# A change to a kernel

A Trainium2 kernel in Tile for eight cores. Each change is traced through the code before it is run; then its result is given, and at the end why.

## The inputs

From the reference program:

~~~python
kernel_name = 'mk_xattn_seq_d2_seqx_r8_f164f6'
~~~

The reference program's inputs, by name, type and shape, before any split over the cores:

~~~text
x: bfloat16 [8, 256, 160]
ctx_768: bfloat16 [8, 512, 96]
L0_xattn_n1_g: bfloat16 [160]
L0_xattn_n1_b: bfloat16 [160]
L0_xattn_q1: bfloat16 [160, 160]
L0_xattn_k1: bfloat16 [160, 160]
L0_xattn_v1: bfloat16 [160, 160]
L0_xattn_o1_w: bfloat16 [160, 160]
L0_xattn_o1_b: bfloat16 [160]
L0_xattn_n2_g: bfloat16 [160]
L0_xattn_n2_b: bfloat16 [160]
L0_xattn_q2: bfloat16 [160, 160]
L0_xattn_k2: bfloat16 [96, 160]
L0_xattn_v2: bfloat16 [96, 160]
L0_xattn_o2_w: bfloat16 [160, 160]
L0_xattn_o2_b: bfloat16 [160]
L0_xattn_n3_g: bfloat16 [160]
L0_xattn_n3_b: bfloat16 [160]
L0_xattn_ff_w1: bfloat16 [160, 1280]
L0_xattn_ff_b1: bfloat16 [1280]
L0_xattn_ff_w2: bfloat16 [640, 160]
L0_xattn_ff_b2: bfloat16 [160]
L1_xattn_Wq: bfloat16 [160, 160]
L1_xattn_Wk: bfloat16 [96, 160]
L1_xattn_Wv: bfloat16 [96, 160]
L1_xattn_Wq_ca: bfloat16 [4, 160]
L1_xattn_Wk_ca: bfloat16 [96, 160]
L1_xattn_Wv_ca: bfloat16 [96, 160]
L1_xattn_Wout: bfloat16 [160, 160]
L1_xattn_b_out: bfloat16 [160]
~~~

## The kernel

This version passes the check below. Lines that stand in the diff are not repeated here, as marked.

~~~python
from concourse import mybir
import concourse.bass as bass
BF = mybir.dt.bfloat16
F32 = mybir.dt.float32
I32 = mybir.dt.int32
ACTF = mybir.ActivationFunctionType
ALU = mybir.AluOpType
AX = mybir.AxisListType
def input_shard_spec():
    b = ("core_a", "core_b", "hbm")
    return {"x": (b, None, None), "ctx_768": (b, None, None)}
def kernel(tc, ins, outs):
    nc = tc.nc
    out = outs[0]
    L0 = lambda n: ins["L0_xattn_" + n]
# ... lines 16 to 21 stand in the diff
        tc.psum_pool(name="scp", bufs=2) as scp,
        tc.psum_pool(name="avp", bufs=1) as avp,
        tc.psum_pool(name="msp", bufs=1) as msp,
    ):
        def T(name, shape, dt=BF):
# ... lines 27 to 93 stand in the diff
        G.iota(pid[:], pattern=[[0, 1]], base=0, channel_multiplier=1)
        lid = T("lidx", [128, 4], I32)
        G.iota(lid[:], pattern=[[1, 4]], base=0, channel_multiplier=0)
        pl = T("plh", [128, 1], I32)
        V.tensor_scalar(pl[:], pid[:], 31, 3, ALU.bitwise_and, ALU.logical_shift_right)
        plf = T("plf", [128, 1], F32)
# ... lines 100 to 186 stand in the diff
            units += [(4, jt, jt % 4, 1) for jt in range(njt)]
            def smat(u, o):
# ... lines 189 to 203 stand in the diff
            V.reciprocal(rl[:], a3[:, :, d])
# ... lines 205 to 288 stand in the diff
                        pattern=[[80, 2], [-20, 8]], channel_multiplier=1)
# ... lines 290 to 295 stand in the diff
        qcn = T("qcn", [96, 8, 32])
        qcT = T("qcT", [128, 2, 96])
        wqT = T("wqT", [80, 2, 160])
        kb = T("kb", [80, 2, 8, 4])
# ... lines 300 to 366 stand in the diff
            V.tensor_tensor(x3[hf][:], ps[:], x2[hf][:], ALU.add)
            cols = slice(128 * hf, 128 * hf + 128)
            pt = MS([128, 2, 128], BF)
# ... lines 370 to 402 stand in the diff
            qcm = T("qcm", [128, 2, 96])
            V.tensor_copy(qcm[:], pt[:])
# ... lines 405 to 420 stand in the diff
                        for jt in range(2):
                            c = 96 * (2 * blk + jt)
                            mm(av[0:96, 21 * h:21 * h + 21], p[:, s, c:c + 96], xg[:, jt, h, 0:21],
                               start=first, stop=True, skip_group_check=True)
                            first = False
            c1 = norm(av, 8, 20, "ca", 96)
            pt = MS([80, 2, 96], BF)
            transp80(c1, pt, 96)
            c1T = T("c1T", [80, 2, 96])
            V.tensor_copy(c1T[:], pt[:])
            ps = MS([96, 8, 4])
            for k in range(2):
                mm(ps[:].rearrange("p h t -> p (h t)"), c1T[:, k, :], Mt[:, k, :], start=(k == 0), stop=(k == 1))
            mx = T("mx", [96, 8], F32)
            V.tensor_reduce(mx[:], ps[:], AX.X, ALU.max)
# ... lines 436 to 442 stand in the diff
            V.reciprocal(rsm[:], sm[:])
# ... lines 444 to 487 stand in the diff
~~~

## The check

Each version is built for the chip and then run in the instruction-level simulator with its race detector on. The run must end, and the outputs must be finite and agree with the reference within bounds. A version can fail by a data race, a semaphore race, a deadlock, NaN or inf, wrong values, a read of memory that it has not written, or a refusal by the build. The simulator fills memory that was never written with NaN and refuses most reads of bytes that still belong to an earlier tile. Tile gives a tile its slot at its first write; tiles of one tag take their slots in the order in which the code first writes them, while other ready work may be reordered; a deadlock over slots is found when the kernel is built.

## Change 1, to the kernel above

~~~diff
--- before.py
+++ after.py
@@ -16,6 +16,9 @@
     L1 = lambda n: ins["L1_xattn_" + n]
     S8 = 8.0 ** -0.5
     S20 = 20.0 ** -0.5
+    G = nc.gpsimd
+    V = nc.vector
+    A = nc.scalar
     with (
         tc.tile_pool(name="sb", bufs=1) as sb,
         tc.tile_pool(name="pp", bufs=4) as pp,
@@ -27,67 +30,64 @@
             return sb.tile(shape, dt, name=name)
         def MS(shape, dt=F32):
             return msp.tile(shape, dt, name="ms")
-        x = T("x", [128, 2, 160])
-        nc.sync.dma_start(out=x[:], in_=ins["x"][0].rearrange("(h p) d -> p h d", p=128))
-        ctx = T("ctx", [128, 4, 96])
-        nc.scalar.dma_start(out=ctx[:], in_=ins["ctx_768"][0].rearrange("(h p) d -> p h d", p=128))
+        def SC():
+            return scp.tile([128, 3, 512], F32, name="sc")
+        def mm(o, l, r, start=True, stop=True, **kw):
+            nc.tensor.matmul(o, l, r, start=start, stop=stop, **kw)
         def wload(eng, name, src, bias=None):
             t = T(name, [81 if bias is not None else 80, 2, src.shape[1]])
             eng.dma_start(out=t[0:80], in_=src.rearrange("(k p) n -> p k n", p=80))
             if bias is not None:
                 eng.dma_start(out=t[80:81, 1, :], in_=bias.rearrange("(o n) -> o n", o=1))
             return t
-        def vload(eng, name, src):
-            t = T(name + "_b", [80, 2])
+        def gbload(eng, n):
+            t = T(n + "gb_b", [80, 2, 2])
             with nc.allow_non_contiguous_dma(reason="tiny"):
-                eng.dma_start(out=t[:], in_=src.rearrange("(k p) -> p k", p=80))
-            f = T(name, [80, 2], F32)
-            nc.gpsimd.tensor_copy(f[:], t[:])
-            return f
-        q1 = wload(nc.sync, "q1", L0("q1"))
-        k1 = wload(nc.scalar, "k1", L0("k1"))
-        n1g = vload(nc.sync, "n1g", L0("n1_g"))
-        n1b = vload(nc.sync, "n1b", L0("n1_b"))
-        v1 = wload(nc.sync, "v1", L0("v1"))
+                eng.dma_start(out=t[:, 0, :], in_=L0(n + "_g").rearrange("(k p) -> p k", p=80))
+                eng.dma_start(out=t[:, 1, :], in_=L0(n + "_b").rearrange("(k p) -> p k", p=80))
+            return t, T(n + "gb", [80, 2, 2], F32)
+        SP = nc.sync
+        x = T("x", [128, 2, 160])
+        SP.dma_start(out=x[:], in_=ins["x"][0].rearrange("(p h) d -> p h d", h=2))
+        ctx = T("ctx", [128, 4, 96])
+        A.dma_start(out=ctx[:], in_=ins["ctx_768"][0].rearrange("(p t) d -> p t d", t=4))
         k2 = T("k2", [96, 160])
-        nc.scalar.dma_start(out=k2[:], in_=L0("k2")[:, :])
+        A.dma_start(out=k2[:], in_=L0("k2")[:, :])
+        gb1b, gb1 = gbload(SP, "n1")
+        k1 = wload(SP, "k1", L0("k1"))
+        q1 = wload(SP, "q1", L0("q1"))
         v2 = T("v2", [96, 160])
-        nc.scalar.dma_start(out=v2[:], in_=L0("v2")[:, :])
-        o1 = wload(nc.sync, "o1", L0("o1_w"), L0("o1_b"))
-        n2g = vload(nc.sync, "n2g", L0("n2_g"))
-        n2b = vload(nc.sync, "n2b", L0("n2_b"))
-        q2 = wload(nc.sync, "q2", L0("q2"))
+        A.dma_start(out=v2[:], in_=L0("v2")[:, :])
+        v1 = wload(SP, "v1", L0("v1"))
+        o1 = wload(SP, "o1", L0("o1_w"), L0("o1_b"))
+        gb2b, gb2 = gbload(SP, "n2")
+        q2 = wload(SP, "q2", L0("q2"))
         wk = T("wk", [96, 160])
-        nc.sync.dma_start(out=wk[:], in_=L1("Wk")[:, :])
+        SP.dma_start(out=wk[:], in_=L1("Wk")[:, :])
         wv = T("wv", [96, 160])
-        nc.sync.dma_start(out=wv[:], in_=L1("Wv")[:, :])
-        o2 = wload(nc.sync, "o2", L0("o2_w"), L0("o2_b"))
-        n3g = vload(nc.sync, "n3g", L0("n3_g"))
-        n3b = vload(nc.sync, "n3b", L0("n3_b"))
-        w1 = wload(nc.sync, "w1", L0("ff_w1"), L0("ff_b1"))
+        SP.dma_start(out=wv[:], in_=L1("Wv")[:, :])
+        wq = wload(SP, "wq", L1("Wq"))
+        ca = T("ca", [4, 96])
+        SP.dma_start(out=ca[:], in_=ins["ctx_768"][0, 508:512, :])
+        wqca = T("wqca", [4, 160])
+        SP.dma_start(out=wqca[:], in_=L1("Wq_ca")[:, :])
+        wkca = T("wkca", [96, 160])
+        SP.dma_start(out=wkca[:], in_=L1("Wk_ca")[:, :])
+        wvca = T("wvca", [96, 160])
+        SP.dma_start(out=wvca[:], in_=L1("Wv_ca")[:, :])
+        wo = wload(SP, "wo", L1("Wout"), L1("b_out"))
+        o2 = wload(SP, "o2", L0("o2_w"), L0("o2_b"))
+        gb3b, gb3 = gbload(SP, "n3")
+        w1 = wload(SP, "w1", L0("ff_w1"), L0("ff_b1"))
         w2 = T("w2", [128, 5, 160])
-        nc.sync.dma_start(out=w2[:], in_=L0("ff_w2").rearrange("(k p) n -> p k n", p=128))
+        SP.dma_start(out=w2[:], in_=L0("ff_w2").rearrange("(k p) n -> p k n", p=128))
         b2z = T("b2z", [81, 160])
-        nc.gpsimd.memset(b2z[:], 0.0)
-        nc.sync.dma_start(out=b2z[80:81, :], in_=L0("ff_b2").rearrange("(o n) -> o n", o=1))
-        wq = wload(nc.sync, "wq", L1("Wq"))
-        ca = T("ca", [4, 96])
-        nc.sync.dma_start(out=ca[:], in_=ins["ctx_768"][0, 508:512, :])
-        wqca = T("wqca", [4, 160])
-        nc.sync.dma_start(out=wqca[:], in_=L1("Wq_ca")[:, :])
-        wkca = T("wkca", [96, 160])
-        nc.sync.dma_start(out=wkca[:], in_=L1("Wk_ca")[:, :])
-        wvca = T("wvca", [96, 160])
-        nc.sync.dma_start(out=wvca[:], in_=L1("Wv_ca")[:, :])
-        wo = wload(nc.sync, "wo", L1("Wout"), L1("b_out"))
-        G = nc.gpsimd
-        V = nc.vector
         nhalf = T("nhalf", [128, 1], F32)
         V.memset(nhalf[:], -0.5)
         warm = T("warm", [128, 1], F32)
-        nc.scalar.activation(warm[:], nhalf[:], ACTF.Exp)
+        A.activation(warm[:], nhalf[:], ACTF.Exp)
         ident = T("ident", [128, 128])
-        V.memset(ident[:], 0.0)
+        G.memset(ident[:], 0.0)
         G.affine_select(out=ident[:], in_=ident[:], compare_op=ALU.not_equal, fill=1.0, base=0,
                         pattern=[[-1, 128]], channel_multiplier=1)
         pid = T("pidx", [128, 1], I32)
@@ -100,87 +100,129 @@
         V.tensor_copy(plf[:], pl[:])
         mask = T("mask", [128, 4], F32)
         V.tensor_scalar(mask[:], lid[:], plf[:, 0:1], None, ALU.is_equal)
-        def mm(o, l, r, start=True, stop=True, **kw):
-            nc.tensor.matmul(o, l, r, start=start, stop=stop, **kw)
-        def layernorm(xin, n):
+        def ln_stats(xin, n):
             st = T("st" + n, [128, 6], F32)
             mv = T("mv" + n, [128, 2], F32)
-            ve = T("ve" + n, [128, 1], F32)
             rs = T("rs" + n, [128, 1], F32)
-            xn = T("xn" + n, [128, 160])
             V.bn_stats(st[:], xin)
             V.bn_aggr(mv[:], st[:])
-            V.tensor_scalar(ve[:], mv[:, 1:2], 1e-5, None, ALU.add)
-            G.tensor_tensor(rs[:], ve[:], nhalf[:], ALU.pow)
+            V.tensor_scalar(rs[:], mv[:, 1:2], 1e-5, None, ALU.add)
+            G.tensor_tensor(rs[:], rs[:], nhalf[:], ALU.pow)
+            return mv, rs
+        def ln_norm(xin, n, mv, rs):
+            xn = T("xn" + n, [128, 160])
             V.tensor_scalar(xn[:], xin, mv[:, 0:1], rs[:, 0:1], ALU.subtract, ALU.mult)
             return xn
         def transp80(src, pt, ident_n=128):
             for k in range(2):
                 nc.tensor.transpose(pt[:, k, :], src[:, 80 * k:80 * k + 80], ident[:ident_n, :ident_n])
-        def ln_T(xin, n, g, b, hT, cols):
-            xn = layernorm(xin, n)
+        def ln_evac(pt, gb, hT, cols, split):
+            for k in range(2):
+                if k == 1 and split:
+                    A.activation(hT[0:80, k, cols], pt[0:80, k, 0:128], ACTF.Identity, bias=gb[:, 1, k:k + 1], scale=gb[:, 0, k:k + 1])
+                else:
+                    V.tensor_scalar(hT[0:80, k, cols], pt[0:80, k, 0:128], gb[:, 0, k:k + 1], gb[:, 1, k:k + 1], ALU.mult, ALU.add)
+        def ln_T(xin, n, gb, hT, cols, split):
+            mv, rs = ln_stats(xin, n)
+            xn = ln_norm(xin, n, mv, rs)
             pt = MS([80, 2, 128], BF)
             transp80(xn, pt)
-            for k in range(2):
-                V.tensor_scalar(hT[0:80, k, cols], pt[:, k, :], g[:, k:k + 1], b[:, k:k + 1], ALU.mult, ALU.add)
-        def projT(dst_ps, w, c0, c1, hT, cols):
-            for k in range(2):
-                mm(dst_ps, w[0:80, k, c0:c1], hT[0:80, k, cols], start=(k == 0), stop=(k == 1))
+            ln_evac(pt, gb, hT, cols, split)
+        reps = {}
         def rep(w, name):
             r = T(name, [80, 2, 4, 32])
             G.tensor_copy(r[:], w[0:80, :, None, 128:160].to_broadcast([80, 2, 4, 32]))
-            return r
-        q1r = rep(q1, "q1r")
-        k1r = rep(k1, "k1r")
-        h1T = T("h1T", [80, 2, 256])
-        for hf in range(2):
-            ln_T(x[:, hf, :], "1%d" % hf, n1g, n1b, h1T, slice(128 * hf, 128 * hf + 128))
-        allc = slice(0, 256)
+            reps[id(w)] = r
+        def wblk(w, k, blk):
+            if blk == 0:
+                return w[0:80, k, 0:128]
+            return reps[id(w)][:, k].rearrange("p a b -> p (a b)")
+        def projT(ps, w, blk, hT, cols):
+            for k in range(2):
+                mm(ps, wblk(w, k, blk), hT[0:80, k, cols], start=(k == 0), stop=(k == 1))
         def qmask(ps, dst):
-            V.tensor_tensor(dst, ps.to_broadcast([128, 4, 128]) if False else ps[:, None, :].to_broadcast([128, 4, 128]),
+            V.tensor_tensor(dst, ps[:, None, :].to_broadcast([128, 4, 128]),
                             mask[:, :, None].to_broadcast([128, 4, 128]), ALU.mult)
-        def qproj(w, wr, hT, cols, qm):
-            for blk in range(2):
-                ps = MS([128, 128])
-                for k in range(2):
-                    mm(ps[:], (w[0:80, k, 0:128] if blk == 0 else wr[:, k, :, :].rearrange("p a b -> p (a b)")),
-                       hT[0:80, k, cols], start=(k == 0), stop=(k == 1))
-                qmask(ps[:], qm[:, blk, :, :])
-        kT1 = T("kT1", [128, 2, 256])
-        for blk in range(2):
-            ps = MS([128, 256])
-            for k in range(2):
-                mm(ps[:], (k1[0:80, k, 0:128] if blk == 0 else k1r[:, k, :, :].rearrange("p a b -> p (a b)")),
-                   h1T[:, k, :], start=(k == 0), stop=(k == 1))
-            nc.scalar.copy(kT1[:, blk, :], ps[:])
-        qm1 = []
-        for hf in range(2):
-            qm = T("qm1%d" % hf, [128, 2, 4, 128])
-            qproj(q1, q1r, h1T, slice(128 * hf, 128 * hf + 128), qm)
-            qm1.append(qm)
+        ctxT = T("ctxT", [96, 512])
+        kT2 = T("kT2", [128, 2, 512])
+        va2 = T("va2", [128, 4, 20, 9])
+        V.memset(va2[:, :, :, 8:9], 1.0)
         va1 = T("va1", [128, 2, 20, 9])
         V.memset(va1[:, :, :, 8:9], 1.0)
-        ps = MS([128, 2, 160])
+        h1T = T("h1T", [80, 2, 256])
+        kT1 = T("kT1", [128, 2, 256])
+        qm1 = [T("qm1%d" % hf, [128, 2, 4, 128]) for hf in range(2)]
+        V.tensor_copy(gb1[:], gb1b[:])
+        stats = [ln_stats(x[:, hf, :], "1%d" % hf) for hf in range(2)]
+        k2r = T("k2r", [96, 4, 32])
+        G.tensor_copy(k2r[:], k2[:, None, 128:160].to_broadcast([96, 4, 32]))
+        rep(k1, "k1r")
+        rep(q1, "q1r")
+        u0 = SC()
+        pt = avp.tile([96, 512], BF, name="av")
+        for t in range(4):
+            nc.tensor.transpose(pt[:, 128 * t:128 * t + 128], ctx[:, t, :], ident[:])
+        A.copy(ctxT[:], pt[:])
+        pts = [MS([80, 2, 128], BF), avp.tile([80, 2, 128], BF, name="av")]
+        for hf in range(2):
+            xn = ln_norm(x[:, hf, :], "1%d" % hf, *stats[hf])
+            transp80(xn, pts[hf])
+            ln_evac(pts[hf], gb1, h1T, slice(128 * hf, 128 * hf + 128), True)
+        for blk in range(2):
+            mm(u0[:, blk, :], k2[:, 0:128] if blk == 0 else k2r[:].rearrange("p a b -> p (a b)"), ctxT[:])
+        A.copy(kT2[:], u0[:, 0:2, :])
+        u1 = SC()
+        projT(u1[:, 1, 0:128], q1, 0, h1T, slice(0, 128))
+        for blk in range(2):
+            projT(u1[:, 2 * blk, 0:256], k1, blk, h1T, slice(0, 256))
+        qmask(u1[:, 1, 0:128], qm1[0][:, 0])
+        for blk in range(2):
+            A.copy(kT1[:, blk, :], u1[:, 2 * blk, 0:256])
+        u2 = SC()
         for jt in range(2):
             for k in range(2):
-                mm(ps[:, jt, :], h1T[:, k, 128 * jt:128 * jt + 128], v1[0:80, k, :], start=(k == 0), stop=(k == 1))
-        for jt in range(2):
-            V.tensor_copy(va1[:, jt, :, 0:8], ps[:, jt, :].rearrange("p (h d) -> p h d", d=8))
-        def attention(units, smat, nav, avmat, scale, n):
-            av = avp.tile([128, 512], F32, name="av")
-            groups = [units[i:i + 3] for i in range(0, len(units), 3)]
-            first = [True]
-            for gi, us in enumerate(groups):
-                sc = scp.tile([128, 3, 512], F32, name="sc")
-                for s, u in enumerate(us):
-                    smat(u, sc[:, s, :])
+                mm(u2[:, 2, 160 * jt:160 * jt + 160], h1T[:, k, 128 * jt:128 * jt + 128], v1[0:80, k, :], start=(k == 0), stop=(k == 1))
+        for t in range(4):
+            mm(u2[:, t // 2, 160 * (t % 2):160 * (t % 2) + 160], ctxT[:, 128 * t:128 * t + 128], v2[:])
+        A.copy(va1[:, :, :, 0:8], u2[:, 2, 0:320].rearrange("p (t h d) -> p t h d", t=2, d=8))
+        for c in range(2):
+            A.copy(va2[:, 2 * c:2 * c + 2, :, 0:8], u2[:, c, 0:320].rearrange("p (t h d) -> p t h d", t=2, d=8))
+        for hf, blk in ((0, 1), (1, 0), (1, 1)):
+            ps = MS([128, 128])
+            projT(ps[:], q1, blk, h1T, slice(128 * hf, 128 * hf + 128))
+            qmask(ps[:], qm1[hf][:, blk])
+        V.tensor_copy(gb2[:], gb2b[:])
+        V.tensor_copy(gb3[:], gb3b[:])
+        class Att:
+            def __init__(self, units, smat, avmat, scale, fin):
+                self.units, self.smat, self.avmat, self.scale, self.fin = units, smat, avmat, scale, fin
+                self.av, self.first = None, True
+        def stream(atts):
+            groups = []
+            for a in atts:
+                gs = [a.units[i:i + 3] for i in range(0, len(a.units), 3)]
+                groups += [(a, us, i == len(gs) - 1) for i, us in enumerate(gs)]
+            scs = {}
+            def S(g):
+                if g < len(groups):
+                    a, us, _ = groups[g]
+                    scs[g] = SC()
+                    for s, u in enumerate(us):
+                        a.smat(u, scs[g][:, s, :])
+            S(0)
+            S(1)
+            for g, (a, us, last) in enumerate(groups):
                 p = pp.tile([128, 3, 512], BF, name="p")
                 m = len(us)
-                nc.scalar.activation(p[:, 0:m, :], sc[:, 0:m, :], ACTF.Exp, scale=scale)
+                A.activation(p[:, 0:m, :], scs[g][:, 0:m, :], ACTF.Exp, scale=a.scale)
+                S(g + 2)
+                if a.av is None:
+                    a.av = avp.tile([128, 512], F32, name="av")
                 for s, u in enumerate(us):
-                    avmat(u, p[:, s, :], av, first)
-            return av
-        def attn8(qm, kT, va, njt, n):
+                    a.avmat(u, p[:, s, :], a)
+                if last:
+                    a.fin(a.av)
+        def attn8(qm, kT, va, njt, fin):
             units = []
             for kk in range(njt):
                 units += [(rg, kk, rg, 0) for rg in range(4)]
@@ -189,15 +231,14 @@
                 g, jt, rg, blk = u
                 r = slice(32 * rg, 32 * rg + 32)
                 mm(o, kT[r, blk, 128 * jt:128 * jt + 128], qm[r, blk, :, :].rearrange("p a b -> p (a b)"))
-            def avmat(u, p, av, first):
+            def avmat(u, p, a):
                 g, jt, rg, blk = u
                 for lh in range(4):
                     h = 4 * g + lh
-                    mm(av[:, 9 * h:9 * h + 9], p[:, 128 * lh:128 * lh + 128], va[:, jt, h, :],
-                       start=first[0], stop=True, skip_group_check=True)
-                    first[0] = False
-            av = attention(units, smat, 180, avmat, S8, n)
-            return norm(av, 20, 8, n)
+                    mm(a.av[:, 9 * h:9 * h + 9], p[:, 128 * lh:128 * lh + 128], va[:, jt, h, :],
+                       start=a.first, stop=True, skip_group_check=True)
+                    a.first = False
+            return Att(units, smat, avmat, S8, fin)
         def norm(av, H, d, n, P=128):
             a3 = av[:P, 0:H * (d + 1)].rearrange("p (h e) -> p h e", e=d + 1)
             rl = T("rl" + n, [P, H], F32)
@@ -205,84 +246,78 @@
             o = T("on" + n, [P, H, d])
             V.tensor_tensor(o[:], a3[:, :, 0:d], rl[:, :, None].to_broadcast([P, H, d]), ALU.mult)
             return o[:].rearrange("p h e -> p (h e)")
-        def oproj(o, w, n, res, xo):
+        oTs = {}
+        for n in ("10", "11", "20", "21", "30", "31"):
+            oTs[n] = T("oT" + n, [81, 2, 128])
+            G.memset(oTs[n][64:81, 1, :], 1.0)
+        def otrans(o, n):
             pt = MS([80, 2, 128], BF)
             transp80(o, pt)
-            oT = T("oT" + n, [81, 2, 128])
-            G.memset(oT[64:81, 1, :], 1.0)
-            V.tensor_copy(oT[0:80], pt[:])
+            V.tensor_copy(oTs[n][0:80], pt[:])
+            return oTs[n]
+        def oproj(o, w, n, res, xo):
+            oT = otrans(o, n)
             ps = MS([128, 160])
             mm(ps[:], oT[0:80, 0, :], w[0:80, 0, :], True, False)
             mm(ps[:], oT[0:81, 1, :], w[0:81, 1, :], False, True)
-            if xo is not None:
-                V.tensor_tensor(xo, ps[:], res, ALU.add)
-            return ps
+            V.tensor_tensor(xo, ps[:], res, ALU.add)
+        x1 = [T("x1%d" % h, [128, 160], F32) for h in range(2)]
+        x2 = [T("x2%d" % h, [128, 160], F32) for h in range(2)]
+        x3 = [T("x3%d" % h, [128, 160], F32) for h in range(2)]
+        h2T = [T("h2T%d" % h, [80, 2, 128]) for h in range(2)]
+        qm2 = [T("qm2%d" % h, [128, 2, 4, 128]) for h in range(2)]
+        h3T = [T("h3T%d" % h, [81, 2, 128]) for h in range(2)]
+        for h in range(2):
+            G.memset(h3T[h][64:81, 1, :], 1.0)
+        hc = slice(0, 128)
+        rep(q2, "q2r")
+        def chain1(hf):
+            def f(av):
+                n = "1%d" % hf
+                oproj(norm(av, 20, 8, n), o1, n, x[:, hf, :], x1[hf][:])
+                ln_T(x1[hf][:], "2%d" % hf, gb2, h2T[hf], hc, False)
+                for blk in range(2):
+                    ps = MS([128, 128])
+                    projT(ps[:], q2, blk, h2T[hf], hc)
+                    qmask(ps[:], qm2[hf][:, blk])
+            return f
+        stream([attn8(qm1[hf], kT1, va1, 2, chain1(hf)) for hf in range(2)])
+        G.memset(b2z[:], 0.0)
+        SP.dma_start(out=b2z[80:81, :], in_=L0("ff_b2").rearrange("(o n) -> o n", o=1))
         def gap20(w, name, rows):
             g = T(name, [rows, 8, 32])
             G.memset(g[:], 0.0)
             G.tensor_copy(g[:, :, 0:20], w[:].rearrange("p (h d) -> p h d", d=20))
             return g[:].rearrange("p h e -> p (h e)")
-        ctxT = T("ctxT", [96, 512])
-        kT2 = T("kT2", [128, 2, 512])
-        va2 = T("va2", [128, 4, 20, 9])
         kT3 = T("kT3", [128, 2, 512])
         va3 = T("va3", [128, 4, 8, 21])
-        def ctx_side2():
-            pt = MS([96, 512], BF)
-            for t in range(4):
-                nc.tensor.transpose(pt[:, 128 * t:128 * t + 128], ctx[:, t, :], ident[:])
-            V.tensor_copy(ctxT[:], pt[:])
-            k2r = T("k2r", [96, 4, 32])
-            G.tensor_copy(k2r[:], k2[:, None, 128:160].to_broadcast([96, 4, 32]))
-            for blk in range(2):
-                ps = MS([128, 512])
-                mm(ps[:], k2[:, 0:128] if blk == 0 else k2r[:].rearrange("p a b -> p (a b)"), ctxT[:])
-                V.tensor_copy(kT2[:, blk, :], ps[:])
-            V.memset(va2[:, :, :, 8:9], 1.0)
-            for t in range(4):
-                ps = MS([128, 160])
-                mm(ps[:], ctxT[:, 128 * t:128 * t + 128], v2[:])
-                V.tensor_copy(va2[:, t, :, 0:8], ps[:].rearrange("p (h d) -> p h d", d=8))
-        def ctx_side3():
-            wkg = gap20(wk, "wkg", 96)
-            for blk in range(2):
-                ps = MS([128, 512])
-                mm(ps[:], wkg[:, 128 * blk:128 * blk + 128], ctxT[:])
-                V.tensor_copy(kT3[:, blk, :], ps[:])
-            V.memset(va3[:, :, :, 20:21], 1.0)
-            for t in range(4):
-                ps = MS([128, 160])
-                mm(ps[:], ctxT[:, 128 * t:128 * t + 128], wv[:])
-                V.tensor_copy(va3[:, t, :, 0:20], ps[:].rearrange("p (h d) -> p h d", d=20))
-        x1 = [T("x1%d" % h, [128, 160], F32) for h in range(2)]
-        x2 = [T("x2%d" % h, [128, 160], F32) for h in range(2)]
-        x3 = [T("x3%d" % h, [128, 160], F32) for h in range(2)]
-        q2r = rep(q2, "q2r")
-        h2T = [T("h2T%d" % h, [80, 2, 128]) for h in range(2)]
-        qm2 = [T("qm2%d" % h, [128, 2, 4, 128]) for h in range(2)]
-        hc = slice(0, 128)
-        def chain1(hf, o):
-            n = "1%d" % hf
-            oproj(o, o1, n, x[:, hf, :], x1[hf][:])
-            ln_T(x1[hf][:], "2%d" % hf, n2g, n2b, h2T[hf], hc)
-            qproj(q2, q2r, h2T[hf], hc, qm2[hf])
-        on1 = [None, None]
-        on1[0] = attn8(qm1[0], kT1, va1, 2, "10")
-        chain1(0, on1[0])
-        ctx_side2()
-        on1[1] = attn8(qm1[1], kT1, va1, 2, "11")
-        chain1(1, on1[1])
+        V.memset(va3[:, :, :, 20:21], 1.0)
+        wkg = gap20(wk, "wkg", 96)
+        u = SC()
+        for blk in range(2):
+            mm(u[:, blk, :], wkg[:, 128 * blk:128 * blk + 128], ctxT[:])
+        A.copy(kT3[:], u[:, 0:2, :])
+        for t in range(3):
+            mm(u[:, 2, 160 * t:160 * t + 160], ctxT[:, 128 * t:128 * t + 128], wv[:])
+        A.copy(va3[:, 0:3, :, 0:20], u[:, 2, 0:480].rearrange("p (t h d) -> p t h d", t=3, d=20))
+        def chain2(hf):
+            def f(av):
+                n = "2%d" % hf
+                oproj(norm(av, 20, 8, n), o2, n, x1[hf][:], x2[hf][:])
+                ln_T(x2[hf][:], "3%d" % hf, gb3, h3T[hf], hc, hf == 1)
+            return f
+        stream([attn8(qm2[hf], kT2, va2, 4, chain2(hf)) for hf in range(2)])
         sel = T("sel", [80, 4, 32])
         G.memset(sel[:], 0.0)
         G.affine_select(out=sel[:], in_=sel[:], compare_op=ALU.not_equal, fill=1.0, base=0,
                         pattern=[[-20, 4], [-1, 32]], channel_multiplier=1)
         G.memset(sel[:, :, 20:32], 0.0)
-        E = T("E", [96, 256])
+        E = T("E", [96, 2, 128])
         G.memset(E[:], 1.0)
         G.affine_select(out=E[:], in_=E[:], compare_op=ALU.is_ge, fill=0.0, base=0,
-                        pattern=[[95, 256]], channel_multiplier=-255)
+                        pattern=[[95, 2], [190, 128]], channel_multiplier=-255)
         G.affine_select(out=E[:], in_=E[:], compare_op=ALU.is_ge, fill=0.0, base=254,
-                        pattern=[[-95, 256]], channel_multiplier=255)
+                        pattern=[[-95, 2], [-190, 128]], channel_multiplier=255)
         hmask = T("hmask", [80, 2, 8])
         G.memset(hmask[:], 1.0)
         G.affine_select(out=hmask[:], in_=hmask[:], compare_op=ALU.is_ge, fill=0.0, base=0,
@@ -290,6 +325,7 @@
         G.affine_select(out=hmask[:], in_=hmask[:], compare_op=ALU.is_ge, fill=0.0, base=19,
                         pattern=[[-80, 2], [20, 8]], channel_multiplier=-1)
         wqg = T("wqg", [128, 2, 8, 32])
+        G.memset(wqg[:], 0.0)
         xg = T("xg", [128, 2, 8, 32])
         G.memset(xg[:], 0.0)
         G.memset(xg[:, :, :, 20:21], 1.0)
@@ -300,67 +336,62 @@
         vb = T("vb", [80, 2, 8, 4])
         Mt = T("Mt", [80, 2, 32])
         Nt = T("Nt", [32, 160])
-        def setup3():
-            G.memset(wqg[:], 0.0)
-            for blk in range(2):
-                ps = MS([128, 160])
-                mm(ps[:], sel[:].rearrange("p a b -> p (a b)"), wq[:, blk, :])
-                V.tensor_copy(wqg[:, blk, :, 0:20], ps[:].rearrange("p (h d) -> p h d", d=20))
-            wqcag = gap20(wqca, "wqcag", 4)
-            ps = MS([96, 256])
-            mm(ps[:], ca[:], wqcag)
-            V.tensor_scalar(qcn[:].rearrange("p h e -> p (h e)"), ps[:], S20, None, ALU.mult)
-            pt = MS([128, 2, 96], BF)
-            for blk in range(2):
-                nc.tensor.transpose(pt[:, blk, :], qcn[:, 4 * blk:4 * blk + 4, :].rearrange("p h e -> p (h e)"), ident[:96, :96])
-            V.tensor_copy(qcT[:], pt[:])
-            pt = MS([80, 2, 160], BF)
+        wqcag = gap20(wqca, "wqcag", 4)
+        caT = ctxT[:].rearrange("p (t j) -> p t j", j=128)[:, :, 127]
+        def ff1(hf):
+            sc = SC()
+            for o, f in ((0, 5), (1, 6), (2, 7), (3, 8), (4, 9), (5, 4), (8, 0), (9, 1), (10, 2), (11, 3)):
+                d = sc[:, o // 4, 128 * (o % 4):128 * (o % 4) + 128]
+                mm(d, w1[0:80, 0, 128 * f:128 * f + 128], h3T[hf][0:80, 0, :], True, False)
+                mm(d, w1[0:81, 1, 128 * f:128 * f + 128], h3T[hf][0:81, 1, :], False, True)
+            return sc
+        ge = [T("ge%d" % h, [128, 640]) for h in range(2)]
+        ff = [T("ff%d" % h, [128, 640]) for h in range(2)]
+        def ffact(hf, sc):
+            A.activation(ge[hf][:], sc[:].rearrange("p a b -> p (a b)")[:, 0:640], ACTF.Gelu)
+            V.tensor_tensor(ff[hf][:, 0:512], sc[:, 2, :], ge[hf][:, 0:512], ALU.mult)
+            V.tensor_tensor(ff[hf][:, 512:640], sc[:, 1, 128:256], ge[hf][:, 512:640], ALU.mult)
+        scA = ff1(0)
+        u = SC()
+        for blk in range(2):
+            mm(u[:, 0, 160 * blk:160 * blk + 160], sel[:].rearrange("p a b -> p (a b)"), wq[:, blk, :])
+        mm(u[:, 0, 320:480], ctxT[:, 384:512], wv[:])
+        A.copy(wqg[:, :, :, 0:20], u[:, 0, 0:320].rearrange("p (b h d) -> p b h d", b=2, d=20))
+        A.copy(va3[:, 3, :, 0:20], u[:, 0, 320:480].rearrange("p (h d) -> p h d", d=20))
+        mm(u[0:96, 1, 0:256], ca[:], wqcag)
+        for i, w in enumerate((wkca, wvca)):
+            for k in range(2):
+                mm(u[0:80, 1, 256 + 8 * i + 4 * k:260 + 8 * i + 4 * k], w[:, 80 * k:80 * k + 80], caT)
+        A.mul(qcn[:].rearrange("p h e -> p (h e)"), u[0:96, 1, 0:256], S20)
+        for i, dst in enumerate((kb, vb)):
+            V.tensor_tensor(dst[:], u[0:80, 1, 256 + 8 * i:264 + 8 * i].rearrange("p (k t) -> p k t", k=2)[:, :, None, :].to_broadcast([80, 2, 8, 4]),
+                            hmask[:, :, :, None].to_broadcast([80, 2, 8, 4]), ALU.mult)
+        uw = u[:].rearrange("p a b -> p (a b)").bitcast(BF)[0:80, 2048:2368].rearrange("p (a n) -> p a n", a=2)
+        for a in range(2):
+            for b in range(2):
+                nc.tensor.transpose(uw[:, a, 80 * b:80 * b + 80], wq[:, b, 80 * a:80 * a + 80], ident[:80, :80])
+        A.copy(wqT[:], uw)
+        uq = u[:].rearrange("p a b -> p (a b)").bitcast(BF)[:, 2400:2592].rearrange("p (a n) -> p a n", a=2)
+        for blk in range(2):
+            nc.tensor.transpose(uq[:, blk, :], qcn[:, 4 * blk:4 * blk + 4, :].rearrange("p h e -> p (h e)"), ident[:96, :96])
+        A.copy(qcT[:], uq)
+        for b in range(2):
             for a in range(2):
-                for b in range(2):
-                    nc.tensor.transpose(pt[:, a, 80 * b:80 * b + 80], wq[:, b, 80 * a:80 * a + 80], ident[:80, :80])
-            V.tensor_copy(wqT[:], pt[:])
-            for w, dst in ((wkca, kb), (wvca, vb)):
-                ps = MS([80, 2, 4])
-                for k in range(2):
-                    mm(ps[:, k, :], w[:, 80 * k:80 * k + 80], ctxT[:, 508:512])
-                for k in range(2):
-                    V.tensor_tensor(dst[:, k, :, :], ps[:, k, None, :].to_broadcast([80, 8, 4]),
-                                    hmask[:, k, :, None].to_broadcast([80, 8, 4]), ALU.mult)
-            ps = MS([80, 2, 32])
-            for b in range(2):
-                for a in range(2):
-                    mm(ps[:, b, :], wqT[:, a, 80 * b:80 * b + 80], kb[:, a, :, :].rearrange("p h t -> p (h t)"), start=(a == 0), stop=(a == 1))
-            V.tensor_scalar(Mt[:], ps[:], S20, None, ALU.mult)
-            ps = MS([32, 160])
-            for a in range(2):
-                mm(ps[:], vb[:, a, :, :].rearrange("p h t -> p (h t)"), wo[0:80, a, :], start=(a == 0), stop=(a == 1))
-            V.tensor_copy(Nt[:], ps[:])
-        h3T = [T("h3T%d" % h, [81, 2, 128]) for h in range(2)]
-        for h in range(2):
-            G.memset(h3T[h][64:81, 1, :], 1.0)
-        def chain2(hf, o):
-            n = "2%d" % hf
-            oproj(o, o2, n, x1[hf][:], x2[hf][:])
-            ln_T(x2[hf][:], "3%d" % hf, n3g, n3b, h3T[hf], hc)
-        def ff1(hf):
-            sc = scp.tile([128, 3, 512], F32, name="sc")
-            fl = sc[:].rearrange("p a b -> p (a b)")
-            for f in range(10):
-                fo = (f + 5) % 10
-                c = 128 * fo
-                mm(fl[:, 128 * f:128 * f + 128], w1[0:80, 0, c:c + 128], h3T[hf][0:80, 0, :], True, False)
-                mm(fl[:, 128 * f:128 * f + 128], w1[0:81, 1, c:c + 128], h3T[hf][0:81, 1, :], False, True)
-            ge = T("ge%d" % hf, [128, 640])
-            ff = T("ff%d" % hf, [128, 5, 128])
-            nc.scalar.activation(ge[:], fl[:, 0:640], ACTF.Gelu)
-            V.tensor_tensor(ff[:].rearrange("p a b -> p (a b)"), fl[:, 640:1280], ge[:], ALU.mult)
-            return ff
+                mm(u[0:80, 0, 32 * b:32 * b + 32], wqT[:, a, 80 * b:80 * b + 80], kb[:, a, :, :].rearrange("p h t -> p (h t)"), start=(a == 0), stop=(a == 1))
+        for a in range(2):
+            mm(u[0:32, 0, 64:224], vb[:, a, :, :].rearrange("p h t -> p (h t)"), wo[0:80, a, :], start=(a == 0), stop=(a == 1))
+        A.mul(Mt[:].rearrange("p a n -> p (a n)"), u[0:80, 0, 0:64], S20)
+        A.copy(Nt[:], u[0:32, 0, 64:224])
+        ffact(0, scA)
+        scB = ff1(1)
+        ffact(1, scB)
         xgT = T("xgT", [128, 2, 256])
         qT3 = T("qT3", [128, 2, 256])
-        def ff2(hf, ff):
+        mnx = [T("mnx%d" % h, [96, 2, 4], F32) for h in range(2)]
+        def ff2(hf):
             ps = MS([128, 160])
             for f in range(5):
-                mm(ps[:], ff[:, f, :], w2[:, f, :], start=(f == 0), stop=False)
+                mm(ps[:], ff[hf][:, 128 * f:128 * f + 128], w2[:, f, :], start=(f == 0), stop=False)
             mm(ps[:], h3T[hf][0:81, 1, :], b2z[:], False, True)
             V.tensor_tensor(xg[:, hf, :, 0:20], ps[:].rearrange("p (h d) -> p h d", d=20),
                             x2[hf][:].rearrange("p (h d) -> p h d", d=20), ALU.add)
@@ -370,33 +401,33 @@
             for blk in range(2):
                 nc.tensor.transpose(pt[:, blk, :], xg[:, hf, 4 * blk:4 * blk + 4, :].rearrange("p h e -> p (h e)"), ident[:])
             V.tensor_copy(xgT[:, :, cols], pt[:])
+        def qproj3(hf):
+            cols = slice(128 * hf, 128 * hf + 128)
             ps = MS([128, 2, 128])
             for cb in range(2):
                 for rb in range(2):
                     mm(ps[:, cb, :], wqg[:, rb, 4 * cb:4 * cb + 4, :].rearrange("p h e -> p (h e)"), xgT[:, rb, cols],
                        start=(rb == 0), stop=(rb == 1))
             V.tensor_copy(qT3[:, :, cols], ps[:])
-        on2 = [None, None]
-        on2[0] = attn8(qm2[0], kT2, va2, 4, "20")
-        chain2(0, on2[0])
-        ctx_side3()
-        setup3()
-        on2[1] = attn8(qm2[1], kT2, va2, 4, "21")
-        chain2(1, on2[1])
-        ffs = [ff1(0), ff1(1)]
-        for h in range(2):
-            ff2(h, ffs[h])
+        def ca_max(hf):
+            cols = slice(128 * hf, 128 * hf + 128)
+            sc = SC()
+            ps = MS([96, 256])
+            for blk in range(2):
+                for lh in range(4):
+                    r = slice(32 * lh, 32 * lh + 32)
+                    d = sc[0:96, lh, 128 * blk:128 * blk + 128] if lh < 3 else ps[:, 128 * blk:128 * blk + 128]
+                    mm(d, qcT[r, blk, :], xgT[r, blk, cols])
+            V.tensor_reduce(mnx[hf][:, :, 0:3].rearrange("p b l -> p l b"), sc[0:96, :, 0:256].rearrange("p l (b j) -> p l b j", b=2),
+                            AX.X, ALU.max, negate=True)
+            V.tensor_reduce(mnx[hf][:, :, 3], ps[:].rearrange("p (b j) -> p b j", b=2), AX.X, ALU.max, negate=True)
+        for hf in range(2):
+            ff2(hf)
+            ca_max(hf)
+            qproj3(hf)
         def ca_branch():
-            for tile_i, hs in enumerate(((0, 1, 2), (3,))):
-                sc = scp.tile([128, 3, 512], F32, name="sc")
-                for s, lh in enumerate(hs):
-                    r = slice(32 * lh, 32 * lh + 32)
-                    for blk in range(2):
-                        mm(sc[0:96, s, 256 * blk:256 * blk + 256], qcT[r, blk, :], xgT[r, blk, :])
-                m = len(hs)
-                for blk in range(2):
-                    V.tensor_reduce(qcn[:, 4 * blk + hs[0]:4 * blk + hs[0] + m, 20:21],
-                                    sc[0:96, 0:m, 256 * blk:256 * blk + 256], AX.X, ALU.max, negate=True)
+            V.tensor_tensor(qcn[:, :, 20:21], mnx[0][:].rearrange("p b l -> p (b l)")[:, :, None],
+                            mnx[1][:].rearrange("p b l -> p (b l)")[:, :, None], ALU.min)
             pt = MS([128, 2, 96], BF)
             for blk in range(2):
                 nc.tensor.transpose(pt[:, blk, :], qcn[:, 4 * blk:4 * blk + 4, :].rearrange("p h e -> p (h e)"), ident[:96, :96])
@@ -405,16 +436,16 @@
             av = avp.tile([128, 512], F32, name="av")
             first = True
             for tile_i, hs in enumerate(((0, 1, 2), (3,))):
-                sc = scp.tile([128, 3, 512], F32, name="sc")
+                sc = SC()
                 m = len(hs)
-                for s, lh in enumerate(hs):
-                    r = slice(32 * lh, 32 * lh + 32)
-                    for blk in range(2):
-                        for jt in range(2):
+                for blk in range(2):
+                    for jt in range(2):
+                        for s, lh in enumerate(hs):
+                            r = slice(32 * lh, 32 * lh + 32)
                             c = 96 * (2 * blk + jt)
                             mm(sc[:, s, c:c + 96], xgT[r, blk, 128 * jt:128 * jt + 128], qcm[r, blk, :])
                 p = pp.tile([128, 3, 512], BF, name="p")
-                nc.scalar.activation(p[:, 0:m, 0:384], sc[:, 0:m, 0:384], ACTF.Exp)
+                A.activation(p[:, 0:m, 0:384], sc[:, 0:m, 0:384], ACTF.Exp)
                 for s, lh in enumerate(hs):
                     for blk in range(2):
                         h = 4 * blk + lh
@@ -436,7 +467,7 @@
             sd = T("sd", [96, 8, 4], F32)
             V.tensor_tensor(sd[:], ps[:], mx[:, :, None].to_broadcast([96, 8, 4]), ALU.subtract)
             pe = T("pe", [96, 8, 4], F32)
-            nc.scalar.activation(pe[:], sd[:], ACTF.Exp)
+            A.activation(pe[:], sd[:], ACTF.Exp)
             sm = T("sm", [96, 8], F32)
             V.tensor_reduce(sm[:], pe[:], AX.X, ALU.add)
             rsm = T("rsm", [96, 8], F32)
@@ -444,44 +475,39 @@
             p2 = T("p2", [96, 8, 4])
             V.tensor_tensor(p2[:], pe[:], rsm[:, :, None].to_broadcast([96, 8, 4]), ALU.mult)
             ps = MS([32, 256])
-            mm(ps[:], p2[:].rearrange("p h t -> p (h t)"), E[:])
+            mm(ps[:], p2[:].rearrange("p h t -> p (h t)"), E[:].rearrange("p h j -> p (h j)"))
             p2T = T("p2T", [32, 256])
             V.tensor_copy(p2T[:], ps[:])
             return p2T
         p2T = ca_branch()
         mine = T("mine", [128, 2, 160])
-        def attn20(hf):
-            units = list(range(8))
+        def attn20(hf, fin):
             cols = slice(128 * hf, 128 * hf + 128)
             def smat(h, o):
                 r = slice(32 * (h % 4), 32 * (h % 4) + 32)
                 for jt in range(4):
                     mm(o[:, 128 * jt:128 * jt + 128], kT3[r, h // 4, 128 * jt:128 * jt + 128], qT3[r, h // 4, cols])
-            def avmat(h, p, av, first):
+            def avmat(h, p, a):
                 for jt in range(4):
-                    rows = 124 if jt == 3 else 128
-                    mm(av[:, 21 * h:21 * h + 21], p[0:rows, 128 * jt:128 * jt + 128], va3[0:rows, jt, h, :],
-                       start=first[0], stop=True, skip_group_check=True)
-                    first[0] = False
-            av = attention(units, smat, 168, avmat, S20, "3")
-            return norm(av, 8, 20, "3%d" % hf)
-        for hf in range(2):
-            o = attn20(hf)
-            pt = MS([80, 2, 128], BF)
-            transp80(o, pt)
-            oT = T("oT3%d" % hf, [81, 2, 128])
-            G.memset(oT[64:81, 1, :], 1.0)
-            V.tensor_copy(oT[0:80], pt[:])
-            ps = MS([128, 160])
-            mm(ps[:], oT[0:80, 0, :], wo[0:80, 0, :], True, False)
-            mm(ps[:], oT[0:81, 1, :], wo[0:81, 1, :], False, False)
-            mm(ps[:], p2T[:, 128 * hf:128 * hf + 128], Nt[:], False, True)
-            V.tensor_tensor(mine[:, hf, :], ps[:], x3[hf][:], ALU.add)
+                    mm(a.av[:, 21 * h:21 * h + 21], p[0:127, 128 * jt:128 * jt + 128], va3[0:127, jt, h, :],
+                       start=a.first, stop=True, skip_group_check=True)
+                    a.first = False
+            return Att(list(range(8)), smat, avmat, S20, fin)
+        def fin3(hf):
+            def f(av):
+                o = norm(av, 8, 20, "3%d" % hf)
+                oT = otrans(o, "3%d" % hf)
+                ps = MS([128, 160])
+                mm(ps[:], oT[0:80, 0, :], wo[0:80, 0, :], True, False)
+                mm(ps[:], oT[0:81, 1, :], wo[0:81, 1, :], False, False)
+                mm(ps[:], p2T[:, 128 * hf:128 * hf + 128], Nt[:], False, True)
+                V.tensor_tensor(mine[:, hf, :], ps[:], x3[hf][:], ALU.add)
+            return f
+        stream([attn20(hf, fin3(hf)) for hf in range(2)])
         every = T("every", [128, 8, 320])
         with tc.collective(replica_groups=[list(range(8))], shared_outs=[every[:]], sems=1) as cc:
             (recv,) = cc.sems
             inc = cc.remote_dma_broadcast_einops(every[:], mine[:].rearrange("p h d -> p (h d)"), remote_sem=recv,
                                                  repeat="R p f -> S p R f")
             cc.wait_inc(recv, inc, acquire=[every[:]])
-        nc.sync.dma_start(out=out[:, :, :].rearrange("r (h p) d -> p r h d", p=128),
-                          in_=every[:].rearrange("p r (h d) -> p r h d", d=160))
+        nc.sync.dma_start(out=out[:, :, :].rearrange("r (p h) d -> p r (h d)", h=2), in_=every[:])
~~~

### Trace

1. Hunks in order.
 - Aliases: `G`, `V` move to the top, and `A` is added there.
 - Loads: `x` and `ctx` become `(p h)` and `(p t)`; `gbload` packs gain and bias into [80,2,2]; `SC()` names the "sc" tile; the `ident` memset moves to GpSimd.
 - Prologue: `ln_stats`/`ln_norm`/`ln_evac`, `reps`, `wblk`; tiles `u0`, `u1`, `u2` of tag "sc"; two "av" tiles in BF.
 - `Att`/`stream`: scores run two groups ahead over 2 "sc" slots and 1 "av" slot.
 - `oTs`, chains and the `b2z` load move; kT3/va3 go through one "sc" tile.
 - `E` becomes [96,2,128]; setup3 becomes one tile `u` with a bitcast; `ff1` gets a new block layout.
 - `ff2`/`qproj3`/`ca_max` with `mnx`; `ca_branch` takes a min; `attn20` uses rows 0:127; the output map changes.

2. Row order. `x` puts row 2p+h at [p,h]. `mine[:, hf, :]` keeps that, and the output uses `"r (p h) d -> p r (h d)", h=2`, the same map. Keys are permuted by partition in both K and V, which a softmax sum does not notice. Context row 4p+t sits at partition p, tile t, so rows 508..511 are partition 127 of tiles 0..3. `p[0:127, ...]` with `va3[0:127, jt, h, :]` drops exactly those four rows, as the old 124 of tile 3 did. `caT` takes `[:, :, 127]` of "(t j)": columns 127, 255, 383, 511, which are rows 508..511 in order.

3. Does `E` still name the right token? The token is 2j+h, so 95·token = 95h+190j. `pattern=[[95, 2], [190, 128]]` with multiplier -255, and its negation with base 254, give 255r ≤ 95·token ≤ 255r+254. Columns flatten as (h j), and `p2T[:, 128*hf:128*hf+128]` is half hf. Values agree.

4. PSUM space: "sc" is 3 banks × 2, "av" 1, "ms" 1; that is 8 banks. The BF tiles named "av" ([96,512] is 1 KiB, [80,2,128] 512 B) fit one bank.

5. Prologue slots. `u0` is read by `A.copy(kT2[:], u0[:, 0:2, :])` before `u1` is written; `u1` ends with qmask and two copies; `u2` ends with va1/va2 copies. The first "av" tile ends at `A.copy(ctxT[:], pt[:])`, before `transp80(xn, pts[1])`. No tile waits on a later line here.

6. Prologue contents. `u1` uses bank 1 for q (0:128), banks 0 and 2 for k (0:256). `u2` holds v1 in bank 2, 160·jt for jt 0,1 with k-pairs consecutive; the second `start=(k == 0)` clears the bank's bits only after jt=0 is complete. v2 pairs t=0,1 in bank 0 and t=2,3 in bank 1; `va2[:, 2*c:2*c+2]` reads them back so. Those are single matmuls, and a cleared bit loses no data.

7. `ln_evac` with split: V reads k=0 and ACT reads k=1 in one bank. The Trainium skill's PSUM page says such reads collide unless kept apart. Both are accesses to one Tile tile, whose same-bank pairs from two engines are serialized. ACT's Identity takes [80,1] F32 scale and bias, giving the same x·g+b.

8. Names. `reps[id(w)]` is keyed by k1, q1, q2; each object stays bound, so ids do not repeat. k1r and q1r are written before `projT(..., blk=1)`, q2r before chain1. gb2 and gb3 are copied before the first stream. Each `oTs` ones row, and h3T's, is written by `memset [64:81]` before `V.tensor_copy(oTs[n][0:80])` or `ln_evac` overwrites 64..79; row 80 stays one. `b2z` is zeroed and loaded before ff2.

9. `stream`, layer 1: 10 units per half give groups 3,3,3,1, eight in all. S(0), S(1) fill both slots; at g=0 Exp reads slot 0, then S(2) takes it. In the middle, g=3 is last of half 0: S(5) is issued, then av, then `fin`, which reads av through `norm`. At g=4 `a.av is None`, so the second av is written after that read. At g=6 and 7 `g < len(groups)` stops S. Program order itself satisfies every slot, so is a cycle possible? No earlier tile needs a later one; p has 4 slots and needs one per trip.

10. Row tiles. Could two 32-row tiles write one bank? smat gives each unit its own bank. `ca_max` puts lh 0,1,2 in banks 0,1,2 and lh 3 in the MS bank; both blk of one lh share a row tile. ca_branch puts lh in bank s. None mix. In `u` bank 1, K=4 `ca` precedes K=96 products; both begin at row group 0 and occupy it, so they are not disjoint row tiles.

11. Setup tile `u`. Bank 0: wq products 0:320, context tile 3 in 320:480, both copied to wqg and va3, then Mt (0:64) and Nt (64:224) overwrite. That write-after-read is on one tile, which Tile orders. Each Mt pair is complete before the next start; Nt's start clears bits only. Bank 1: qcn 0:256, kb/vb 256..271. Bitcast views: 2048:2368 and 2400:2592 of 3072 halfwords lie in bank 2 (2048..3071). Transposed runs are 80 or 96 long, from even offsets, so each pair fills an aligned word, as the Trainium skill's PSUM page demands for 2-byte transposes. Whether `bitcast` is accepted on this view is not settled by a printed line; the shapes match.

12. ACT copies to wqg of [128,2,8,20] and va3 of [128,3,8,20] have three free dims. The kb/vb multiply has one PSUM and one SBUF input over [80,2,8,4]; both are legal.

13. `ff1`. Gates f=5..9 are at o=0..4, columns 0:640, all written before Gelu. Values f=0..3 at o=8..11 are bank 2, f=4 at o=5 is bank 1, 128:256. `ffact` multiplies bank 2 by ge 0:512 and 128:256 of bank 1 by ge 512:640: f pairs with f+5. Unwritten blocks o=6,7 are not read. Slots: scA, u, then scB after `ffact(0, scA)`; free by then.

14. `ca_max`. Reduce over j of [96,3,2,128] gives [96,3,2], written through `"p b l -> p l b"`; `[:, :, 3]` takes the MS part. All 8 entries per half are written. min of negated maxima is the negated overall maximum, and (b l) is head 4b+l, the order of qcn. qcT was copied before column 20 changes, and its row 20 is zero from `gap20`, so the ones of xg add nothing to the maximum.

15. Weighing: row order, slots, banks and first writes all close. The riskiest new access is the bitcast views inside `u`, closed by bank 2 belonging to them alone. Reuse of bank 0 closes on Tile's ordering within a tile. What remains is a possible refusal of some view. The forecast is a pass.

Verdict before the run: it passes the check (chance of passing: 83 in 100).

### Result

The version passed the check.

## Why change 1 passed

A near version was refused by the build:

~~~text
AssertionError: matmul: the stationary operand (lhsT) lowers to [[160, 96], [0, 4], [1, 32]], which must be a [K, M] pattern with exactly one free dimension (got 3 dims including the partition dim); slice or rearrange lhsT so its free dims merge (the compiler back end: "RHS AP can only have one free dimension")
~~~

From that version to this one:

~~~diff
--- before.py
+++ after.py
@@ -129,8 +129,13 @@
             transp80(xn, pt)
             ln_evac(pt, gb, hT, cols, split)
+        reps = {}
+        def rep(w, name):
+            r = T(name, [80, 2, 4, 32])
+            G.tensor_copy(r[:], w[0:80, :, None, 128:160].to_broadcast([80, 2, 4, 32]))
+            reps[id(w)] = r
         def wblk(w, k, blk):
             if blk == 0:
                 return w[0:80, k, 0:128]
-            return w[0:80, k, None, 128:160].to_broadcast([80, 4, 32])
+            return reps[id(w)][:, k].rearrange("p a b -> p (a b)")
         def projT(ps, w, blk, hT, cols):
             for k in range(2):
@@ -150,4 +155,8 @@
         V.tensor_copy(gb1[:], gb1b[:])
         stats = [ln_stats(x[:, hf, :], "1%d" % hf) for hf in range(2)]
+        k2r = T("k2r", [96, 4, 32])
+        G.tensor_copy(k2r[:], k2[:, None, 128:160].to_broadcast([96, 4, 32]))
+        rep(k1, "k1r")
+        rep(q1, "q1r")
         u0 = SC()
         pt = avp.tile([96, 512], BF, name="av")
@@ -161,12 +170,13 @@
             ln_evac(pts[hf], gb1, h1T, slice(128 * hf, 128 * hf + 128), True)
         for blk in range(2):
-            mm(u0[:, blk, :], k2[:, 0:128] if blk == 0 else k2[:, None, 128:160].to_broadcast([96, 4, 32]), ctxT[:])
+            mm(u0[:, blk, :], k2[:, 0:128] if blk == 0 else k2r[:].rearrange("p a b -> p (a b)"), ctxT[:])
         A.copy(kT2[:], u0[:, 0:2, :])
         u1 = SC()
         projT(u1[:, 1, 0:128], q1, 0, h1T, slice(0, 128))
         for blk in range(2):
-            projT(u1[:, 0, 256 * blk:256 * blk + 256], k1, blk, h1T, slice(0, 256))
+            projT(u1[:, 2 * blk, 0:256], k1, blk, h1T, slice(0, 256))
         qmask(u1[:, 1, 0:128], qm1[0][:, 0])
-        A.copy(kT1[:].rearrange("p b j -> p (b j)"), u1[:, 0, :])
+        for blk in range(2):
+            A.copy(kT1[:, blk, :], u1[:, 2 * blk, 0:256])
         u2 = SC()
         for jt in range(2):
@@ -261,4 +271,5 @@
             G.memset(h3T[h][64:81, 1, :], 1.0)
         hc = slice(0, 128)
+        rep(q2, "q2r")
         def chain1(hf):
             def f(av):
~~~

The easiest place to break was the stationary operand of the second key block. `projT` and the `u0` loop need channels 128..159 four times over, as 128 columns. The near version took them as a broadcast, `k2[:, None, 128:160].to_broadcast([96, 4, 32])`. Its message prints that operand: `[[160, 96], [0, 4], [1, 32]]`, 96 partitions with a row of 160, which is `k2` and no other weight reached before it. A step of 0 over 4 cannot merge with a step of 1 over 32, so two free dims remain, and the message allows a stationary operand exactly one. That rule comes from the message.

This version materialises the copies. `G.tensor_copy(k2r[:], ...)` fills a [96, 4, 32] tile, and `k2r[:].rearrange("p a b -> p (a b)")` has steps 32 and 1, merging to one run of 128. `rep(k1, "k1r")`, `rep(q1, "q1r")` and `rep(q2, "q2r")` do the same for `wblk`, each traced before its first `blk == 1` use. The kernel before change 1 had such copies too.

In the near version, `wblk` would give `k1`, `q1` and `q2` the same zero-step dim; those matmuls come after `u0` and were not run. The `kT1` move to banks 0 and 2 is not named by the message.

On a chip. No chip run of this version is shown, and a pass in the simulator leaves that open.

The trace in hindsight. The forecast was right. No step that the verdict rests on is false. The summary in step 1 is too short: only tiles 0 to 2 of `va3` go through the "sc" tile that holds `kT3`, and tile 3 goes through the setup tile `u`, as step 11 says. Step 8 came nearest: it checked that the replicas are keyed and written in time, but not why they must exist; no step tested the stationary operands against the one-free-dimension rule, the one on which the near version failed. The counts recompute: 10 units per half in groups 3,3,3,1, PSUM 6+1+1 = 8 banks, halfwords 2048..3071 for bank 2. The doubt left open in step 11, whether `bitcast` on this view is accepted, is settled for the builder and the simulator by the pass.

To carry over. When a matmul weight is to repeat columns through `to_broadcast`, write out the stationary operand's steps and check that its free dims merge into one; a zero step does not merge, whereas a materialised copy with contiguous columns does.
